# A change to a kernel

A Trainium2 kernel in raw Bass. Each change is traced through the code before it is run; then its result is given, and at the end why.

## The inputs

From the reference program:

~~~python
kernel_name = 'mk_decoder_preln_d1_seqx_r4_7cb0f6'
~~~

The reference program's inputs, by name, type and shape:

~~~text
x: float32 [2, 1024, 256]
ctx_768: float32 [2, 77, 192]
L0_attn_Wq: float32 [256, 256]
L0_attn_bq: float32 [256]
L0_attn_Wk: float32 [256, 256]
L0_attn_bk: float32 [256]
L0_attn_Wv: float32 [256, 256]
L0_attn_bv: float32 [256]
L0_attn_Wo: float32 [256, 256]
L0_attn_bo: float32 [256]
L0_attn_Wrf: float32 [1, 16, 16, 64]
L0_xattn_Wq: float32 [256, 256]
L0_xattn_bq: float32 [256]
L0_xattn_Wk: float32 [192, 256]
L0_xattn_bk: float32 [256]
L0_xattn_Wv: float32 [192, 256]
L0_xattn_bv: float32 [256]
L0_xattn_Wo: float32 [256, 256]
L0_xattn_bo: float32 [256]
L0_ffn_w_q: float32 [256, 512]
L0_ffn_w_k: float32 [256, 512]
L0_ffn_w_gate: float32 [256, 64]
L0_ffn_value_experts: float32 [8, 8, 256, 64]
L0_ffn_output_experts: float32 [8, 8, 64, 256]
~~~

## The kernel

This version passes the check below. Parts that the changes do not touch are left out, as marked.

~~~python
import concourse.bass as bass
from concourse import mybir
from contextlib import ExitStack
def decoder_layer(nc: bass.Bass, d, out: bass.AP):
    fp32 = mybir.dt.float32
    fp32r = mybir.dt.float32r
    bf16 = mybir.dt.bfloat16
    u32 = mybir.dt.uint32
    ALU = mybir.AluOpType
    ACT = mybir.ActivationFunctionType
    AX = mybir.AxisListType
    ACROSS_MAX = bass.bass_isa.ReduceOp.max
    P = 128
    B, S, D = d["x"].shape
    TT = S // P
    CH = 512
    NC = S // CH
    TC = CH // P
    DA = D // P
    HALF = P // 2
    H1, HD1, NF = 16, 16, 64
    V1W = HD1 + 1
    PAIRS1 = H1 // 2
    WIN = 3 * 2 * V1W
    EPS_LN = 1e-5
    H2, HD2 = 8, 32
    DCP, SKV = d["ctxT"].shape[0], d["ctxT"].shape[2] // B
    V2W = HD2 + 1
    K2 = H2 * SKV
    K2C = -(-K2 // P)
    K2L = K2 - (K2C - 1) * P
    FIRST2 = [c * P // SKV for c in range(K2C)]
    HEADS2 = [(min((c + 1) * P, K2) - 1) // SKV + 1 - FIRST2[c] for c in range(K2C)]
    WIDE2 = max(HEADS2) * V2W
    SCALE2 = float(HD2) ** -0.5
    H3, HD3, E3 = 8, 64, 8
    PAIRS3 = H3 // 2
    SCALE3 = float(HD3) ** -0.5
    HK = H3 * HD3
    G = H3 * E3
    BLOCKS = [(c, j) for c in range(NC) for j in range(TC * (c + 1))]
    NB = len(BLOCKS)
    NEP = E3 * PAIRS3
    RING = 4
    LAG = 2
    SLOTS = 2
    MASKS = 4
    SUMMED = [(0, 0), (0, 1), (0, 2), (1, 0), (0, 3), (1, 1), (1, 2), (1, 3)]
    SUMMED += [(e, p) for e in range(2, E3) for p in range(PAIRS3)]
    LAST_OF = {e: max(n for n, (x, _) in enumerate(SUMMED) if x == e) for e in range(E3)}
    GW = G + H3
    ctx = ExitStack()
    with ctx:
        def sb(name, shape, dt=fp32):
            return ctx.enter_context(nc.sbuf_tensor(name, shape, dt))
        X = sb("X", [P, B, TT, D])
        WkT, WqT, WvT, WoT = (sb(n, [P, DA, D]) for n in ("WkT", "WqT", "WvT", "WoT"))
        W0 = sb("W0", [P, DA, H1 // DA * NF])
        W2q, W2o = sb("W2q", [P, DA, D]), sb("W2o", [P, DA, D])
        Wg = sb("Wg", [P, DA, 96])
# ... lines 61 to 69 left out
        head_of = const[:, 2 * P:2 * P + 96]
# ... lines 71 to 86 left out
        REGION = 15960
        region = sb("region", [P, REGION])
        at = [0]
        def view(words):
            v = region[:, at[0]:at[0] + words]
            at[0] += words
            assert at[0] <= REGION, at
            return v
# ... lines 95 to 105 left out
        kk = phi_all.rearrange("p (a s) -> p a s", a=DA)
        V1_all = view((TT - 1) * H1 * V1W + (PAIRS1 - 1) * 2 * V1W + WIN)
        V1 = V1_all[:, 0:TT * H1 * V1W].rearrange("p (t h w) -> p t h w", t=TT, h=H1)
        mk_all = view(TT * H1)
        mk = mk_all.rearrange("p (t h) -> p t h", t=TT)
        ak_all = view(TT * H1)
        ak = ak_all.rearrange("p (t h) -> p t h", t=TT)
        ak_top = view(H1)
        k_max = view(H1)
# ... lines 115 to 117 left out
        cxT = view(2 * DA * P).rearrange("p (i a s) -> p i a s", i=2, a=DA)
        phT = view(2 * H1 * NF).rearrange("p (i n) -> p i n", i=2)
        at[0] = 0
        V3 = view(TT * PAIRS3 * 3 * HD3).rearrange("p (t a k) -> p t a k", t=TT, a=PAIRS3)
# ... lines 122 to 125 left out
        PT = view(RING * CH).rearrange("p (n s) -> p n s", n=RING)
        after = at[0]
# ... lines 128 to 144 left out
        hot_rows = nc.dram_tensor("hot_rows", (B, G, S), bf16, kind="Internal").ap()
        gate_rows = nc.dram_tensor("gate_rows", (B, H3, S), fp32, kind="Internal").ap()
        halves_kept = nc.dram_tensor("halves_kept", (2 * E3, 2, P, 4 * D), fp32, kind="Internal").ap()
        ps = ctx.enter_context(nc.psum_tensor("ps", [P, 8, CH], fp32))
        PER = dict(
            var_ready=3 * TT, rstd_ready=3 * TT, xn_ready=3 * TT, xnT_ps=3 * TT, xT_ready=3 * TT, bias_added=2 * TT,
            k_ps=2 * NC, k_sb=2 * NC, q_ps=2 * NC, q_sb=2 * NC, v_ps=TT, v_sb=TT, kk_sb=1, kk_ps=1,
            fk_ps=TT, mk_ready=DA * TT, fk_sub=TT, e_ready=TT, ak_top_ready=1, k_max_ready=1, ak_ready=1, w_ready=1, wv_ready=1,
            n_ps=2, n_blk=2 * PAIRS1, za_ps=1, n_ready=3,
            f_ps=2 * TT, top_ready=2 * TT * DA, f_sub=2 * TT, f_exp=2 * TT, fT_ps=2 * TT, fT_sb=2 * TT,
            num_ps=2 * TT, cx_ready=2 * TT, cxT_ps=2 * TT, cxT_sb=2 * TT, y_ps=2 * TT,
            q2_ps=2 * NC, q2_sb=2 * NC,
            gate_ps=NC, gate_exp=NC, g_ready=NC, gT_ps=1, gT_a=1,
            val_ps=TT * E3, val_a=TT, val_v=TT * (E3 - 1), v3_ready=TT + 1,
# ... lines 159 to 165 left out
        sem = {n: ctx.enter_context(nc.semaphore(n)) for n in PER}
        (const_in, cols_in, rows_in, kv_in, x_first, x_second, x_next, front_in, later_in, w3_in, expert_in,
         v2_placed, stored, cleared, blocks_clear, casts, w3_hi, w3_lo, c2k_ps, c2v_ps, c2k_sb, c2v_sb, dve_step) = (
            ctx.enter_context(nc.semaphore(n)) for n in (
# ... lines 170 to 172 left out
        rows_kept, gates_in = (ctx.enter_context(nc.semaphore(n)) for n in ("rows_kept", "gates_in"))
        mask_in = [ctx.enter_context(nc.semaphore(f"mask_in{i}")) for i in range(MASKS)]
        piece_kept, piece_in = ([ctx.enter_context(nc.semaphore(f"{n}{i}")) for i in range(SLOTS)]
                                for n in ("piece_kept", "piece_in"))
        block = ctx.enter_context(nc.Block())
        def until(eng, name, b, k):
            if b * PER[name] + k > 0:
                eng.wait_ge(sem[name], b * PER[name] + k)
        SETUP = 7
        LOADS_KV, LOADS_FRONT, LOADS_LATER = 5, 4, 4
        N1_RUNS = [(0, 1, 0), (1, PAIRS1 - 1, 2 * V1W), (PAIRS1 - 1, PAIRS1, 4 * V1W)]
        PIECES = 2 * E3
        V2_RUNS = [(h, max(h * SKV, c * P), min((h + 1) * SKV, (c + 1) * P), c)
                   for c in range(K2C) for h in range(FIRST2[c], FIRST2[c] + HEADS2[c])]
        SPLIT_AT = (3, 8)
        ROUND_AT = {(5, 4): 0, (5, 6): 1, (5, 8): 2, (5, 10): 3, (6, 6): 4, (7, 6): 5}
        PARTS = [(p, c * CH, (c + 1) * CH) for p in range(PAIRS3) for c in range(NC)]
        PARTS[-1:] = [(PAIRS3 - 1, CH, CH + CH // 2), (PAIRS3 - 1, CH + CH // 2, S)]
        STATS_AT = {3 * t + 2: t for t in range(TT)}
        APPLY_AT = {3 * t + 4: t for t in range(TT)}
        TURN_AT = {3 * t + 5: t for t in range(TT)}
        QUERIES_AT = {3: (0,), 4: (1,), 7: (2, 3)}
        OFFSET = (0, 10)
        VALUES_AT = OFFSET[1] + TT + 1
        LAST = VALUES_AT + TT
        GATES_AT, GATE_BANK = (VALUES_AT + 2, VALUES_AT + 5), (6, 5)
        SCORES = [(t, c) for t in range(TT) for c in range(t // TC + 1)]
        SCORES_AT = {3: (0, 1, 2), 4: (3, 4), 5: (5, 6), 6: (7, 8), 7: (9, 10), 8: (11,)}
        MAX_ROW_AT = 9
        PROJECT_AT = (3, 5, 7, 10)
        SUM_BANK = (3, 7)
        MAX_BANKS = 3
        max_bank = lambda h, m: ((4, 5, 7) if h == 0 else (0, 1, 2))[m % MAX_BANKS]
        PROJECT_FIRST, SCORES_FIRST = 4 * TT, 5 * TT + 4
        ENDS = [sum(TC * (k + 1) for k in range(c + 1)) for c in range(NC)]
        def row_bank(b, a, t):
            return 7 if a else 3 if b else 2 + t % 2
        def due(s, lag):
            return [(a, s - OFFSET[a] - lag) for a in range(2) if 0 <= s - OFFSET[a] - lag < TT]
        def piece_used(eng, b, q):
            if q < E3:
                until(eng, "val_ps", b, (q + 1) * TT)
            else:
                until(eng, "mo_used", b, LAST_OF[q - E3] + 1)
        def piece_here(eng, b, q):
            if b == 0 and q < E3:
                until(eng, "piece_lo", 0, q + 1)
            else:
                eng.wait_ge(piece_in[q % SLOTS], 32 * ((b * PIECES + q - E3) // SLOTS + 1))
# ... lines 222 to 249 left out
            def keep_rows(b):
                until(sp, "gT_a", b, 1)
                sp.dma_start(hot_rows[b], hot_T).then_inc(rows_kept, 16)
                sp.dma_start(gate_rows[b], gate_T).then_inc(rows_kept, 16)
            def fetch_piece(b, q):
                for half, w in enumerate((expert_hi, expert_lo)):
                    sp.dma_start(w[:, q % SLOTS, :].bitcast(fp32), halves_kept[q, half]
                                 ).then_inc(piece_in[q % SLOTS], 16)
            def fetch_mask(b, n):
                e, p = SUMMED[n]
                for i in range(2):
                    row = (2 * p + i) * E3 + e
                    sp.dma_start(masks[i * HALF:(i + 1) * HALF, n % MASKS, :],
                                 hot_rows[b, row:row + 1, :].broadcast_to([HALF, S])
                                 ).then_inc(mask_in[n % MASKS], 16)
# ... lines 265 to 313 left out
        def _(pool):
            cleared_so_far = [0]
            def clear(what, value):
                pool.memset(what, value).then_inc(cleared, 1)
                cleared_so_far[0] += 1
                pool.wait_ge(cleared, cleared_so_far[0])
            clear(minus_half[:, :], -0.5)
            def piece_low(b, q):
                g = b * PIECES + q
                until(pool, "piece_hi", b, q + 1)
                pool.tensor_tensor(expert_lo[:, g % SLOTS, :], expert[:, :],
                                   expert_hi[:, g % SLOTS, :].bitcast(fp32), ALU.subtract
                                   ).then_inc(sem["piece_lo"], 1)
                until(pool, "piece_lo", b, q + 1)
            def queries_low(b, h):
                i, own = h % 2, HALF * (h % 2)
                until(pool, "qq_ready", b, 2 * h + 1)
                if h >= 2:
                    until(pool, "st_ps", b, (h - 1) * NB)
                pool.tensor_tensor(qx[i][own:own + HALF, :], raw[own:own + HALF, 0, :],
                                   qq[i][own:own + HALF, :].bitcast(fp32), ALU.subtract
                                   ).then_inc(sem["qx_ready"], 1)
                until(pool, "qx_ready", b, h + 1)
            for b in range(B):
                def rstd_of(b, a, t):
                    until(pool, "var_ready", b, a * TT + t + 1)
                    pool.tensor_tensor(rstd[:, t % 2, :], ve[:, t % 2, :], minus_half[:, :],
                                       ALU.pow).then_inc(sem["rstd_ready"], 1)
                    until(pool, "rstd_ready", b, a * TT + t + 1)
                def add_bias(b, a, t):
                    until(pool, "xn_ready", b, a * TT + t + 1)
                    if b + a + t == 0:
                        pool.wait_ge(rows_in, 16)
                    pool.tensor_tensor(X[:, b, t, :], X[:, b, t, :], rows[:, 1 + a, :],
                                       ALU.add).then_inc(sem["bias_added"], 1)
                    until(pool, "bias_added", b, a * TT + t + 1)
                def norm_step(b, a, s):
                    if s < TT:
                        rstd_of(b, a, s)
                    if s and a < 2:
                        add_bias(b, a, s - 1)
# ... lines 355 to 374 left out
                until(pool, "ak_top_ready", b, 1)
                pool.partition_all_reduce(k_max, ak_top, P, ACROSS_MAX).then_inc(sem["k_max_ready"], 1)
                if b == 0:
                    for q in range(SLOTS):
# ... lines 379 to 389 left out
                for t in range(TT):
                    until(pool, "val_v", b, TT * (E3 - 2) + t + 1)
                    pool.tensor_tensor(V3_heads[:, t], V3_heads[:, t],
                                       gtop[:, t, :].rearrange("p (a i) -> p a i", i=2).unsqueeze(3)
                                       .broadcast_to([P, PAIRS3, 2, HD3]), ALU.mult).then_inc(sem["v3_ready"], 1)
                    until(pool, "v3_ready", b, t + 2)
                def outputs_low(k):
                    p, c0, c1 = PARTS[k]
                    until(pool, "o_round", b, k + 1)
                    pool.tensor_tensor(o_lo(p)[:, c0:c1], oT[:, p, c0:c1], o_lo(p)[:, c0:c1].bitcast(fp32),
                                       ALU.subtract).then_inc(sem["o_lo_ready"], 1)
                    until(pool, "o_lo_ready", b, k + 1)
                for h in range(H3):
# ... lines 403 to 418 left out
        def _(act):
            def copy(dst, src, name):
                act.activation(dst, src, ACT.Copy).then_inc(sem[name], 1)
            def norm_evac(b, a, t):
                until(act, "xnT_ps", b, a * TT + t + 1)
                if a == 2:
                    act.activation(wide_hi[:, :, t * P:(t + 1) * P],
                                   ps[:, 7, 0:D].rearrange("p (a s) -> p a s", a=DA), ACT.Copy)
                copy(xT[:, :, t * P:(t + 1) * P],
                     ps[:, row_bank(b, a, t), 0:D].rearrange("p (a s) -> p a s", a=DA), "xT_ready")
            def biased(dst, n, bank, col, ready, name, b):
                c, half = n // 2, n % 2
                until(act, ready, b, n + 1)
                act.activation(dst[:, half, c * CH:(c + 1) * CH], ps[:, bank + n % 2, :], ACT.Identity,
                               bias=cols[:, col + half:col + half + 1]).then_inc(sem[name], 1)
            def piece_high(b, q):
                g = b * PIECES + q
                act.wait_ge(expert_in, 16 * (g + 1))
                if SLOTS <= q < E3 + SLOTS:
                    piece_used(act, b, q - SLOTS)
                if q >= SLOTS:
                    act.wait_ge(piece_kept[q % SLOTS], 32 * (q // SLOTS))
                copy(expert_hi[:, g % SLOTS, :], expert[:, :], "piece_hi")
# ... lines 442 to 454 left out
            for b in range(B):
                for n in range(2 * NC):
                    biased(kqT, n, 2, 2, "k_ps", "k_sb", b)
                until(act, "k_sb", b, 2 * NC)
                act.activation(kk, kqT, ACT.Square).then_inc(sem["kk_sb"], 1)
                for t in range(TT):
                    for n in QUERIES_AT.get(t, ()):
                        biased(kqT, n, 7 - n % 2, 0, "q_ps", "q_sb", b)
                    until(act, "fk_sub", b, t + 1)
                    act.activation(E1[:, t, :], E1[:, t, :], ACT.Exp).then_inc(sem["e_ready"], 1)
                    if b == 0 and t in (1, 4):
                        i = t // 4
                        act.wait_ge(w3_in, 16 * (i + 1))
                        act.activation(W3_hi[:, i].rearrange("p a n -> p (a n)"), expert[:, :], ACT.Copy
                                       ).then_inc(w3_hi, 1)
                def gates(c):
                    until(act, "gate_ps", b, c + 1)
                    act.activation(g3[:, c * TC:(c + 1) * TC].rearrange("p t h e -> p (t h e)"),
                                   ps[:, GATE_BANK[c], 0:TC * G], ACT.Exp, scale=-1.0).then_inc(sem["gate_exp"], 1)
                until(act, "ak_ready", b, 1)
                act.activation(ak_all, ak_all, ACT.Exp).then_inc(sem["w_ready"], 1)
                for s in range(LAST):
                    if b == 0 and s in (2, 3):
                        piece_high(b, s - 2)
                    for a, t in due(s, 1):
                        until(act, "fT_ps", b, a * TT + t + 1)
                        if a + t == 0:
# ... lines 482 to 490 left out
                    for a, t in due(s, 0):
                        wide, scale = (H1 * NF, 1.0) if a == 0 else (K2, SCALE2)
                        until(act, "f_sub", b, a * TT + t + 1)
                        act.activation(phi[:, t % 2, 0:wide], phi[:, t % 2, 0:wide], ACT.Exp,
                                       scale=scale).then_inc(sem["f_exp"], 1)
                    for a, t in due(s, 3):
# ... lines 497 to 513 left out
                def qk_evac(p, n):
                    i, c = n // NC, n % NC
                    until(act, "qk_ps", b, p * 2 * NC + n + 1)
                    if p and n == 0:
                        until(act, "kst_ready", b, 4 * p)
                        until(act, "qx_ready", b, 2 * p)
                        until(act, "kx_ready", b, 2 * p)
                        until(act, "qq_ready", b, 4 * p)
                    act.activation(raw[:, i, c * CH:(c + 1) * CH], ps[:, 6, :], ACT.Copy,
                                   scale=(SCALE3, 1.0)[i]).then_inc(sem["qk_sb"], 1)
                def split(h, k):
                    i, own, oth = h % 2, HALF * (h % 2), HALF * (1 - h % 2)
                    if k == 0:
                        until(act, "qk_sb", b, (h // 2 + 1) * 2 * NC)
                        if h >= 2:
                            until(act, "st_ps", b, (h - 1) * NB)
                        copy(qq[i][own:own + HALF, :], raw[own:own + HALF, 0, :], "qq_ready")
                    elif k == 1:
                        copy(qq[i][oth:oth + HALF, :], raw[own:own + HALF, 0, :], "qq_ready")
                    else:
                        copy(kx[i][own:own + HALF, :], raw[own:own + HALF, 1, :], "kx_ready")
                def rounded(k):
                    p, c0, c1 = PARTS[k]
                    until(act, "oT_ready", b, k + 1)
                    copy(o_lo(p)[:, c0:c1], oT[:, p, c0:c1], "o_round")
                def spread_gates(p):
                    act.wait_ge(rows_kept, 32 * (b + 1))
                    until(act, "oT_ready", b, NC * p)
                    for i in range(2):
                        act.dma_start(gb[i * HALF:(i + 1) * HALF, :],
                                      gate_rows[b, 2 * p + i:2 * p + i + 1, :].broadcast_to([HALF, S])
                                      ).then_inc(gates_in, 16)
                def evacuate(h, c):
                    own, oth, cs = HALF * (h % 2), HALF * (1 - h % 2), slice(c * CH, (c + 1) * CH)
                    until(act, "av_used", b, h * NB + ENDS[c])
                    if h % 2 == 0 and h:
                        until(act, "oT_ready", b, (h // 2 - 1) * NC + c + 1)
                    copy(oT[own:own + HALF, h // 2, cs], ps[own:own + HALF, SUM_BANK[c], :], "o_sb")
                    copy(rden[own:own + HALF, cs], ps[oth:oth + HALF, SUM_BANK[c], :], "o_sb")
# ... lines 553 to 590 left out
        def _(dve):
            steps = [0]
            def step(ins):
                steps[0] += 1
                ins.then_inc(dve_step, 1)
                dve.wait_ge(dve_step, steps[0])
            def norm_stats(b, a, t):
                i = t % 2
                step(dve.bn_stats(st[:, i, :], X[:, b, t, :]))
                step(dve.bn_aggr(mv[:, i, :], st[:, i, :]))
                dve.tensor_scalar(ve[:, i, :], mv[:, i, 1:2], EPS_LN, None, ALU.add).then_inc(sem["var_ready"], 1)
            def norm_apply(b, a, t):
                i, idx = t % 2, a * TT + t
                x = X[:, b, t, :]
                until(dve, "rstd_ready", b, idx + 1)
                if idx >= 2:
                    until(dve, "xnT_ps", b, idx - 1)
                dve.tensor_scalar(xn[:, i, :], x, mv[:, i, 0:1], rstd[:, i, 0:1],
                                  ALU.subtract, ALU.mult).then_inc(sem["xn_ready"], 1)
            dve.memset(kblk[:, :, :, :], 0.0).then_inc(blocks_clear, 1)
            dve.memset(vblk[:, :, :, :], 0.0).then_inc(blocks_clear, 1)
# ... lines 612 to 622 left out
            dve.tensor_copy(neg[:, :, :], neg_f).then_inc(casts, 1)
            step(dve.memset(v2[:, :, :, HD2:V2W], 1.0))
            for bb in range(B):
                dve.wait_ge(c2v_ps, bb + 1)
                dve.tensor_tensor(v2[:, bb, :, 0:HD2],
                                  ps[0:SKV, 6 + bb, 0:D].rearrange("p (h k) -> p h k", h=H2),
                                  bv2[0:SKV].rearrange("p (h k) -> p h k", h=H2),
                                  ALU.add).then_inc(c2v_sb, 1)
            for b in range(B):
                step(dve.memset(V1_all, 1.0))
                for t in range(TT):
                    f = ps[:, 2 - 2 * (t % 2):4 - 2 * (t % 2), :].rearrange("p g (a h f) -> p a g h f", a=DA, f=NF)
                    m4 = mk[:, t, :].rearrange("p (a g h) -> p a g h", a=DA, g=2)
                    e4 = E1[:, t, :].rearrange("p (a g h f) -> p a g h f", a=DA, g=2, f=NF)
                    until(dve, "fk_ps", b, t + 1)
                    for a in range(DA):
                        dve.tensor_reduce(m4[:, a], f[:, a], AX.X, ALU.max).then_inc(sem["mk_ready"], 1)
                    for a in range(DA):
                        until(dve, "mk_ready", b, t * DA + a + 1)
                        last = dve.tensor_tensor(e4[:, a], f[:, a],
                                                 m4[:, a].unsqueeze(3).broadcast_to([P, 2, H1 // 4, NF]),
                                                 ALU.subtract)
                    last.then_inc(sem["fk_sub"], 1)
                    until(dve, "v_ps", b, t + 1)
                    dve.tensor_tensor(V1[:, t, :, 0:HD1],
                                      ps[:, 4 + t % 2, 0:D].rearrange("p (h k) -> p h k", h=H1),
                                      rows[:, 0, :].rearrange("p (h k) -> p h k", h=H1),
                                      ALU.add).then_inc(sem["v_sb"], 1)
                until(dve, "kk_ps", b, 1)
                step(dve.scalar_tensor_tensor(ak_all, ps[:, 6, 0:TT * H1], -0.5, mk_all, ALU.mult, ALU.add))
                dve.tensor_reduce(ak_top, ak.rearrange("p t h -> p h t"), AX.X, ALU.max
                                  ).then_inc(sem["ak_top_ready"], 1)
                def gates(c):
                    ts = slice(c * TC, (c + 1) * TC)
                    g3f = g3[:, ts].rearrange("p t h e -> p (t h e)")
                    g3c, gwc, onec, hotc, gt, gi = (v[:, ts] for v in (g3, gw, one, hot, gtop, gidx))
                    each = lambda v: v.unsqueeze(3).broadcast_to([P, TC, H3, E3])
                    until(dve, "gate_exp", b, c + 1)
                    step(dve.tensor_scalar(g3f, g3f, 1.0, None, ALU.add))
                    step(dve.reciprocal(g3f, g3f))
                    step(dve.tensor_reduce(gt, g3c, AX.X, ALU.max))
                    step(dve.tensor_tensor(onec, g3c, each(gt), ALU.is_equal))
                    step(dve.scalar_tensor_tensor(gwc.rearrange("p t h e -> p (t h) e"),
                                                  onec.rearrange("p t h e -> p (t h) e"), -float(E3),
                                                  iota_e.unsqueeze(1).broadcast_to([P, TC * H3, E3]),
                                                  ALU.mult, ALU.add))
                    step(dve.tensor_reduce(gi, gwc, AX.X, ALU.min))
                    dve.tensor_tensor(hotc, gwc, each(gi), ALU.is_equal).then_inc(sem["g_ready"], 1)
                until(dve, "k_max_ready", b, 1)
                dve.tensor_tensor(ak, ak, k_max.unsqueeze(1).broadcast_to([P, TT, H1]),
                                  ALU.subtract).then_inc(sem["ak_ready"], 1)
                until(dve, "w_ready", b, 1)
                dve.tensor_tensor(V1.rearrange("p t h w -> p (t h) w"), V1.rearrange("p t h w -> p (t h) w"),
                                  ak_all.unsqueeze(2).broadcast_to([P, TT * H1, V1W]),
                                  ALU.mult).then_inc(sem["wv_ready"], 1)
                for s in range(LAST):
                    if s - 2 in GATES_AT:
                        gates(GATES_AT.index(s - 2))
                    if s == 2:
                        until(dve, "za_ps", b, 1)
                        for k0, k1, w0 in N1_RUNS:
                            dens = N1w[:, k0:k1, w0 + HD1:w0 + 2 * V1W:V1W]
                            dve.tensor_tensor(dens, dens, ps[:, 6, 2 * k0:2 * k1].rearrange("p (a i) -> p a i", i=2),
                                              ALU.add).then_inc(sem["n_ready"], 1)
                    for a, t in due(s, 0):
                        i = t % 2
                        H = (H1, H2)[a]
                        until(dve, "f_ps", b, a * TT + t + 1)
                        F = (NF, SKV)[a]
# ... lines 692 to 694 left out
                        for q in range(DA):
                            dve.tensor_reduce(m[:, q], f[:, q], AX.X, ALU.max).then_inc(sem["top_ready"], 1)
                        if t >= 2:
                            until(dve, "fT_ps", b, a * TT + t - 1)
                        for q in range(DA):
                            until(dve, "top_ready", b, (a * TT + t) * DA + q + 1)
                            last = dve.tensor_tensor(o[:, q], f[:, q],
                                                     m[:, q].unsqueeze(3).broadcast_to([P, 2, H // 4, F]),
                                                     ALU.subtract)
                        last.then_inc(sem["f_sub"], 1)
                    if s == 1:
                        until(dve, "n_ps", b, 2)
                        until(dve, "windows_clear", b, 1)
                        for k in range(PAIRS1):
                            w0 = k * 2 * V1W - N1_at(k)
                            n1 = ps[:, 4 + k // 4, k % 4 * P:k % 4 * P + 2 * V1W]
                            dve.tensor_copy(N1w[0:HALF, k, w0:w0 + V1W], n1[0:HALF, 0:V1W]
                                            ).then_inc(sem["n_blk"], 1)
                            dve.tensor_copy(N1w[HALF:P, k, w0 + V1W:w0 + 2 * V1W], n1[HALF:P, V1W:2 * V1W]
                                            ).then_inc(sem["n_blk"], 1)
                    for a, t in due(s, 2):
                        i = t % 2
                        H, HD, W = (H1, HD1, V1W) if a == 0 else (H2, HD2, V2W)
# ... lines 718 to 722 left out
                        dve.tensor_tensor(cx[:, i, :].rearrange("p (h k) -> p h k", h=H), num[:, :, 0:HD],
                                          rc[:, i, 0:H].unsqueeze(2).broadcast_to([P, H, HD]),
                                          ALU.mult).then_inc(sem["cx_ready"], 1)
                    for a, t in due(s, 5):
                        norm_apply(b, a + 1, t)
                    for a, t in due(s, 7):
                        if a:
                            cs = slice(t * P, (t + 1) * P)
                            until(dve, "xT_ready", b, 2 * TT + t + 1)
                            dve.tensor_tensor(wide_lo[:, :, cs], xT[:, :, cs], wide_hi[:, :, cs].bitcast(fp32),
                                              ALU.subtract).then_inc(sem["x_lo"], 1)
                    for a, t in due(s, 4):
                        until(dve, "y_ps", b, a * TT + t + 1)
# ... lines 736 to 738 left out
                def split(h):
                    i, own, oth = h % 2, HALF * (h % 2), HALF * (1 - h % 2)
                    until(dve, "qk_sb", b, (h // 2 + 1) * 2 * NC)
                    if h >= 2:
                        until(dve, "st_ps", b, (h - 1) * NB)
                    dve.tensor_copy(kst[i][own:own + HALF, :], raw[own:own + HALF, 1, :]
                                    ).then_inc(sem["kst_ready"], 1)
                    until(dve, "kst_ready", b, 2 * h + 1)
                    dve.tensor_tensor(kst[i][oth:oth + HALF, :], raw[own:own + HALF, 1, :],
                                      kst[i][own:own + HALF, :].bitcast(fp32), ALU.subtract
                                      ).then_inc(sem["kst_ready"], 1)
                def maximum(h, m):
                    i, (t, c) = h % 2, SCORES[m]
                    if h >= 2 and m == 0:
                        until(dve, "mxT_ps", b, h - 1)
                    w, at_mx = min(CH, (t + 1) * P - c * CH), t + c * (TT - TC)
                    until(dve, "s_ps", b, h * NB + m + 1)
                    dve.tensor_reduce(mx[:, i, at_mx:at_mx + 1], ps[:, max_bank(h, m), 0:w], AX.X, ALU.max
                                      ).then_inc(sem["s_max"], 1)
                    if m == NB - 1:
                        until(dve, "s_max", b, (h + 1) * NB)
                        dve.tensor_tensor(mx[:, i, TC:TT], mx[:, i, TC:TT], mx[:, i, TT:NB], ALU.max
                                          ).then_inc(sem["tile_max"], 1)
                def max_row(h):
                    i, oth = h % 2, HALF * (1 - h % 2)
                    until(dve, "mxT_ps", b, h + 1)
                    if b == 0 and h < 2:
                        dve.wait_ge(cleared, SETUP)
                    dve.scalar_tensor_tensor(qx[i][oth:oth + TT, :].rearrange("p (t s) -> p t s", t=TT),
                                             ps[0:TT, 6, 0:P].unsqueeze(1).broadcast_to([TT, TT, P]), -1.0,
                                             ident[0:TT, 0:TT].unsqueeze(2).broadcast_to([TT, TT, P]),
                                             ALU.mult, ALU.mult).then_inc(sem["m_row"], 1)
                def inverted(k, c0, c1):
                    until(dve, "o_sb", b, 2 * (NC * (2 * PARTS[k][0] + 1) + c0 // CH + 1))
                    step(dve.reciprocal(rden[:, c0:c1], rden[:, c0:c1]))
                def weighted(k):
                    p, c0, c1 = PARTS[k]
                    cs = slice(c0, c1)
                    if c0 == 0:
                        dve.wait_ge(gates_in, 32 * (b * PAIRS3 + p + 1))
                    step(dve.tensor_tensor(rden[:, cs], rden[:, cs], gb[:, cs], ALU.mult))
                    dve.tensor_tensor(oT[:, p, cs], oT[:, p, cs], rden[:, cs], ALU.mult
                                      ).then_inc(sem["oT_ready"], 1)
                def normalise(k):
                    inverted(k, *PARTS[k][1:])
                    weighted(k)
# ... lines 785 to 812 left out
                def masked(n):
                    p, i = SUMMED[n][1], n % 2
                    dve.wait_ge(mask_in[n % MASKS], 32 * ((b * NEP + n) // MASKS + 1))
                    if n < 2:
                        until(dve, "st_ps", b, (H3 - 1 + n) * NB)
                    else:
                        until(dve, "mo_used", b, n - 1)
                    dve.tensor_tensor(kst[i][:, :], oT[:, p, :], masks[:, n % MASKS, :], ALU.mult
                                      ).then_inc(sem["mo_hi_ready"], 1)
                    until(dve, "o_lo_ready", b, min(NC * (p + 1), len(PARTS) - 1) + p // (PAIRS3 - 1))
                    dve.tensor_tensor(qq[i][:, :], o_lo(p).bitcast(fp32), masks[:, n % MASKS, :], ALU.mult
                                      ).then_inc(sem["mo_lo_ready"], 1)
# ... lines 825 to 836 left out
                for i in range(TC):
                    if i == 0:
                        until(dve, "mo_used", b, NEP)
                    dve.tensor_tensor(X[:, b, 2 * i:2 * i + 2, :],
                                      ps[:, 4 + i, :].rearrange("p (t n) -> p t n", t=2),
                                      X[:, b, 2 * i:2 * i + 2, :], ALU.add).then_inc(sem["out_ready"], 1)
        @block.tensor
        def _(pe):
            mm = pe.matmul
            def norm_transpose(b, a, t):
                idx = a * TT + t
                until(pe, "xn_ready", b, idx + 1)
                until(pe, "xT_ready", b, idx if b + a else idx - 1)
                for h in range(DA):
                    last = pe.transpose(ps[:, row_bank(b, a, t), h * P:(h + 1) * P],
                                        xn[:, t % 2, h * P:(h + 1) * P], ident)
                last.then_inc(sem["xnT_ps"], 1)
# ... lines 854 to 871 left out
            def projection(n, bank, w, name):
                c, half = n // 2, n % 2
                for i in range(DA):
                    last = mm(ps[:, bank + n % 2, :], w[:, i, half * P:(half + 1) * P],
                              xT[:, i, c * CH:(c + 1) * CH], start=(i == 0), stop=(i == DA - 1))
                last.then_inc(sem[name], 1)
            def cross_keys_values():
                pe.wait_ge(kv_in, 16 * LOADS_KV)
                for a in range(DA):
                    for i in range(2):
                        last = mm(ps[:, a, 0:B * SKV], W2k[:, i, a * P:(a + 1) * P], ctxT[:, i, :],
                                  start=(i == 0), stop=(i == 1))
                last.then_inc(c2k_ps, 1)
                for bb in range(B):
                    for i in range(2):
                        last = mm(ps[0:SKV, 6 + bb, 0:D], ctxT[:, i, bb * SKV:(bb + 1) * SKV], W2v[:, i, :],
                                  start=(i == 0), stop=(i == 1))
                    last.then_inc(c2v_ps, 1)
# ... lines 890 to 894 left out
            for b in range(B):
# ... lines 896 to 900 left out
                until(pe, "k_sb", b, 2 * NC)
                pe.wait_ge(c2k_sb, B)
                pe.wait_ge(c2v_sb, B)
                if b:
                    until(pe, "out_ready", b - 1, TC)
                for t in range(TT):
                    if t == 1:
                        until(pe, "kk_sb", b, 1)
                        for m in range(TT * DA):
                            last = mm(ps[:, 6, m * 8:m * 8 + 96], kk[:, m % DA, m // DA * P:(m // DA + 1) * P],
                                      head_of, start=(m == 0), stop=(m == TT * DA - 1), skip_group_check=True)
                        last.then_inc(sem["kk_ps"], 1)
                    if t >= 2:
                        until(pe, "fk_sub", b, t - 1)
                    for a in range(DA):
                        for g in range(2):
                            r, wide = slice(g * HALF, (g + 1) * HALF), CH // 2
                            last = mm(ps[:, 2 - 2 * (t % 2) + g, a * wide:(a + 1) * wide],
                                      kqT[r, a, t * P:(t + 1) * P], W0[r, a, g * wide:(g + 1) * wide],
                                      start=True, stop=True)
                    last.then_inc(sem["fk_ps"], 1)
                    if t >= 2:
                        until(pe, "v_sb", b, t - 1)
                    for i in range(DA):
                        last = mm(ps[:, 4 + t % 2, 0:D], xT[:, i, t * P:(t + 1) * P], WvT[:, i, :],
                                  start=(i == 0), stop=(i == DA - 1))
                    last.then_inc(sem["v_ps"], 1)
                    for n in QUERIES_AT.get(t, ()):
                        until(pe, "q_sb", b, n)
                        projection(n, 7 - n % 2, WqT, "q_ps")
                until(pe, "fk_sub", b, TT - 1)
                if b == 0:
                    pe.wait_ge(later_in, 16 * LOADS_LATER)
                def gates(c):
                    until(pe, "xT_ready", b, 2 * TT + (c + 1) * TC)
                    until(pe, "cx_ready", b, 2 * TT)
                    if c:
                        until(pe, "var_ready", b, 3 * TT)
                    for t in range(TC):
                        for i in range(DA):
                            last = mm(ps[:, GATE_BANK[c], t * G:t * G + 96],
                                      xT[:, i, (c * TC + t) * P:(c * TC + t + 1) * P], Wg[:, i, :],
                                      start=(t + i == 0), stop=(t == TC - 1 and i == DA - 1), skip_group_check=True)
                    last.then_inc(sem["gate_ps"], 1)
                for s in range(LAST):
                    for a, t in due(s, 0):
# ... lines 947 to 954 left out
                        for i in range(DA):
                            for g in range(2):
                                r, cols_of = slice(g * HALF, (g + 1) * HALF), slice(g * wide, (g + 1) * wide)
                                last = mm(ps[:, 2 + g, i * wide:(i + 1) * wide], kqT[r, i, t * P:(t + 1) * P],
                                          W0[r, i, cols_of] if a == 0 else kblk[r, b, i, cols_of],
                                          start=True, stop=True)
                        last.then_inc(sem["f_ps"], 1)
                    if s == 2:
                        until(pe, "n_blk", b, 2 * PAIRS1)
                        for k0, k1, w0 in N1_RUNS:
                            last = mm(ps[:, 6, 2 * k0:2 * k1], eps_blk,
                                      N1w[:, k0:k1, w0 + HD1:w0 + 2 * V1W:V1W], start=True, stop=True)
                        last.then_inc(sem["za_ps"], 1)
                    for a, t in due(s, 1):
                        until(pe, "f_exp", b, a * TT + t + 1)
                        until(pe, "fk_sub", b, TT)
                        until(pe, "fT_sb", b, a * TT + t)
                        for k in range((PAIRS1, K2C)[a]):
                            r = P if a == 0 else min(P, K2 - k * P)
                            last = pe.transpose(ps[0:r, k // TC, k % TC * P:(k % TC + 1) * P],
                                                phi[:, t % 2, k * P:k * P + r], ident)
                        last.then_inc(sem["fT_ps"], 1)
                    if s < 2:
                        until(pe, "e_ready", b, TT)
                        until(pe, "wv_ready", b, 1)
                        for p in range(s * PAIRS1 // 2, (s + 1) * PAIRS1 // 2):
                            for t in range(TT):
                                c0 = (t * PAIRS1 + p) * 2 * V1W
                                last = mm(ps[:, 4 + p // 4, p % 4 * P:p % 4 * P + WIN], E1[:, t, p * P:(p + 1) * P],
                                          V1_all[:, c0:c0 + WIN], start=(t == 0), stop=(t == TT - 1))
                        last.then_inc(sem["n_ps"], 1)
                    for a, t in due(s, 2):
# ... lines 987 to 991 left out
                        for k in range(chunks):
                            if a == 0:
                                w0, w, r, src = N1_at(k), WIN, P, N1w[:, k, :]
                            else:
                                w0, w, r = FIRST2[k] * V2W, HEADS2[k] * V2W, min(P, K2 - k * P)
                                src = vblk[0:r, b, k, 0:w]
                            last = mm(ps[:, 6, w0:w0 + w], phT[0:r, t % 2, k * P:(k + 1) * P], src,
                                      start=(k == 0), stop=(k == chunks - 1), skip_group_check=True)
                        last.then_inc(sem["num_ps"], 1)
                    for a, t in due(s, 3):
# ... lines 1002 to 1006 left out
                    for a, t in due(s, 4):
# ... lines 1008 to 1010 left out
                        for i in range(DA):
                            last = mm(ps[:, 5, 0:D], cxT[:, t % 2, i, :], (WoT, W2o)[a][:, i, :],
                                      start=(i == 0), stop=(i == DA - 1))
                        last.then_inc(sem["y_ps"], 1)
# ... lines 1015 to 1031 left out
                def project(p, n):
                    which, c = n // NC, n % NC
                    until(pe, "qk_sb", b, p * 2 * NC + n)
                    if n in (0, 2 * NC - 1) and p:
                        until(pe, "m_row", b, 2 * p - 1 + (n > 0))
                    parts = [(w, x, i) for i in range(DA)
                             for w, x in ((W3_hi, wide_hi), (W3_lo, wide_hi), (W3_hi, wide_lo))]
                    for k, (w, x, i) in enumerate(parts):
                        last = mm(ps[:, 6, :], w[:, which, i, p * P:(p + 1) * P], x[:, i, c * CH:(c + 1) * CH],
                                  start=(k == 0), stop=(k == len(parts) - 1))
                    last.then_inc(sem["qk_ps"], 1)
# ... lines 1043 to 1058 left out
                def max_rows(h):
                    until(pe, "tile_max", b, h + 1)
                    until(pe, "qk_sb", b, min((h + 1) // 2 + 1, PAIRS3) * 2 * NC - (h % 2 and h + 1 < H3))
                    pe.transpose(ps[0:TT, 6, 0:P], mx[:, h % 2, 0:TT], ident).then_inc(sem["mxT_ps"], 1)
# ... lines 1063 to 1142 left out
def kernel(x, ctx_768, L0_attn_Wq, L0_attn_bq, L0_attn_Wk, L0_attn_bk, L0_attn_Wv, L0_attn_bv, L0_attn_Wo,
# ... lines 1144 to 1149 left out
    P = 128
    arr = lambda a: np.asarray(a)
    def halves(w):
        w = arr(w)
        return w.reshape(w.shape[0] // P, P, -1).transpose(1, 0, 2)
    x, c = arr(x), arr(ctx_768)
    B, S, D = x.shape
    DC = c.shape[2]
    f = x.dtype
    wrf = arr(L0_attn_Wrf)[0]
    H1, HD1, NF = wrf.shape
# ... lines 1161 to 1164 left out
    E, H, _, K = ve.shape
# ... lines 1166 to 1170 left out
    TT = S // P
    const = np.concatenate([
        np.eye(P), np.where(r // NF == k // NF, 1e-6, 0.0),
        (r // HD1 == np.arange(96)[None, :]), (r % (H * E) == np.arange(H * E)[None, :]),
        np.tile(np.arange(E)[None, :], (P, 1))], axis=1).astype(f)
# ... lines 1176 to 1196 left out
    for name, a in data.items():
        a = np.ascontiguousarray(a)
        arrays[f"in_{name}"] = a
        d[name] = nc.dram_tensor(f"in_{name}", a.shape, mybir.dt.from_np(a.dtype), kind="ExternalInput").ap()
    out = nc.dram_tensor("out_0", (B, S, D), mybir.dt.from_np(x.dtype), kind="ExternalOutput").ap()
# ... lines 1202 to 1205 left out
~~~

## The check

Each version is built for the chip and then run in the instruction-level simulator with its race detector on. The run must end, and the outputs must be finite and agree with the reference within bounds. A version can fail by a data race, a semaphore race, a deadlock, NaN or inf, wrong values, a read of memory that it has not written, or a refusal by the build. The simulator fills memory that was never written with NaN and refuses most reads of bytes that still belong to an earlier tile. The race detector takes semaphore waits and drains, with what follows from them, as order. Queue order serves between TensorE's matmuls and transposes, except in the row-tile case below; on another engine it does not order a compute instruction's write after an earlier compute instruction's read, whatever the distance. It also counts as data races, when nothing orders them, two engines on one PSUM bank and 32-partition quadrant, reads included; two matmuls from different row tiles of one tiling mode into one bank and quadrant; and two Pool instructions in which different Q7 cores both read or both write the same 16 partitions, the cores being counted from each operand's start partition. A wait on an engine's compute instruction covers its earlier compute instructions. Most reads of SBUF or PSUM bytes last written under another tensor's name are refused, padding included.

## Change 1, to the kernel above

~~~diff
--- before.py
+++ after.py
@@ -22,6 +22,7 @@
     V1W = HD1 + 1
     PAIRS1 = H1 // 2
     WIN = 3 * 2 * V1W
+    FIRST_SUMS = H1 // 2 + 4
     EPS_LN = 1e-5
     H2, HD2 = 8, 32
     DCP, SKV = d["ctxT"].shape[0], d["ctxT"].shape[2] // B
@@ -149,7 +150,7 @@
         PER = dict(
             var_ready=3 * TT, rstd_ready=3 * TT, xn_ready=3 * TT, xnT_ps=3 * TT, xT_ready=3 * TT, bias_added=2 * TT,
             k_ps=2 * NC, k_sb=2 * NC, q_ps=2 * NC, q_sb=2 * NC, v_ps=TT, v_sb=TT, kk_sb=1, kk_ps=1,
-            fk_ps=TT, mk_ready=DA * TT, fk_sub=TT, e_ready=TT, ak_top_ready=1, k_max_ready=1, ak_ready=1, w_ready=1, wv_ready=1,
+            fk_ps=TT, mk_ready=DA * TT, fk_sub=TT, e_ready=TT, ak_top_ready=1, k_max_ready=1, ak_ready=1, w_ready=1, wv_ready=2, v_ones=2,
             n_ps=2, n_blk=2 * PAIRS1, za_ps=1, n_ready=3,
             f_ps=2 * TT, top_ready=2 * TT * DA, f_sub=2 * TT, f_exp=2 * TT, fT_ps=2 * TT, fT_sb=2 * TT,
             num_ps=2 * TT, cx_ready=2 * TT, cxT_ps=2 * TT, cxT_sb=2 * TT, y_ps=2 * TT,
@@ -191,6 +192,7 @@
         STATS_AT = {3 * t + 2: t for t in range(TT)}
         APPLY_AT = {3 * t + 4: t for t in range(TT)}
         TURN_AT = {3 * t + 5: t for t in range(TT)}
+        SQUARES_AT = {1: range(0, 2), 2: range(2, 6), 5: range(6, 10), 6: range(10, 14), 7: range(14, 16)}
         QUERIES_AT = {3: (0,), 4: (1,), 7: (2, 3)}
         OFFSET = (0, 10)
         VALUES_AT = OFFSET[1] + TT + 1
@@ -460,6 +462,9 @@
                 for t in range(TT):
                     for n in QUERIES_AT.get(t, ()):
                         biased(kqT, n, 7 - n % 2, 0, "q_ps", "q_sb", b)
+                    if t == TT - 1:
+                        until(act, "ak_ready", b, 1)
+                        act.activation(ak_all, ak_all, ACT.Exp).then_inc(sem["w_ready"], 1)
                     until(act, "fk_sub", b, t + 1)
                     act.activation(E1[:, t, :], E1[:, t, :], ACT.Exp).then_inc(sem["e_ready"], 1)
                     if b == 0 and t in (1, 4):
@@ -471,8 +476,6 @@
                     until(act, "gate_ps", b, c + 1)
                     act.activation(g3[:, c * TC:(c + 1) * TC].rearrange("p t h e -> p (t h e)"),
                                    ps[:, GATE_BANK[c], 0:TC * G], ACT.Exp, scale=-1.0).then_inc(sem["gate_exp"], 1)
-                until(act, "ak_ready", b, 1)
-                act.activation(ak_all, ak_all, ACT.Exp).then_inc(sem["w_ready"], 1)
                 for s in range(LAST):
                     if b == 0 and s in (2, 3):
                         piece_high(b, s - 2)
@@ -629,7 +632,13 @@
                                   bv2[0:SKV].rearrange("p (h k) -> p h k", h=H2),
                                   ALU.add).then_inc(c2v_sb, 1)
             for b in range(B):
-                step(dve.memset(V1_all, 1.0))
+                dve.memset(V1[:, :, :, HD1:V1W], 1.0).then_inc(sem["v_ones"], 1)
+                dve.memset(V1_all[:, TT * H1 * V1W:], 1.0).then_inc(sem["v_ones"], 1)
+                def key_weights():
+                    until(dve, "kk_ps", b, 1)
+                    step(dve.scalar_tensor_tensor(ak_all, ps[:, 6, 0:TT * H1], -0.5, mk_all, ALU.mult, ALU.add))
+                    dve.tensor_reduce(ak_top, ak.rearrange("p t h -> p h t"), AX.X, ALU.max
+                                      ).then_inc(sem["ak_top_ready"], 1)
                 for t in range(TT):
                     f = ps[:, 2 - 2 * (t % 2):4 - 2 * (t % 2), :].rearrange("p g (a h f) -> p a g h f", a=DA, f=NF)
                     m4 = mk[:, t, :].rearrange("p (a g h) -> p a g h", a=DA, g=2)
@@ -637,21 +646,24 @@
                     until(dve, "fk_ps", b, t + 1)
                     for a in range(DA):
                         dve.tensor_reduce(m4[:, a], f[:, a], AX.X, ALU.max).then_inc(sem["mk_ready"], 1)
+                    if t == TT - 1:
+                        until(dve, "mk_ready", b, TT * DA)
+                        key_weights()
                     for a in range(DA):
                         until(dve, "mk_ready", b, t * DA + a + 1)
                         last = dve.tensor_tensor(e4[:, a], f[:, a],
                                                  m4[:, a].unsqueeze(3).broadcast_to([P, 2, H1 // 4, NF]),
                                                  ALU.subtract)
                     last.then_inc(sem["fk_sub"], 1)
+                    if t == TT - 1:
+                        until(dve, "k_max_ready", b, 1)
+                        dve.tensor_tensor(ak, ak, k_max.unsqueeze(1).broadcast_to([P, TT, H1]),
+                                          ALU.subtract).then_inc(sem["ak_ready"], 1)
                     until(dve, "v_ps", b, t + 1)
                     dve.tensor_tensor(V1[:, t, :, 0:HD1],
                                       ps[:, 4 + t % 2, 0:D].rearrange("p (h k) -> p h k", h=H1),
                                       rows[:, 0, :].rearrange("p (h k) -> p h k", h=H1),
                                       ALU.add).then_inc(sem["v_sb"], 1)
-                until(dve, "kk_ps", b, 1)
-                step(dve.scalar_tensor_tensor(ak_all, ps[:, 6, 0:TT * H1], -0.5, mk_all, ALU.mult, ALU.add))
-                dve.tensor_reduce(ak_top, ak.rearrange("p t h -> p h t"), AX.X, ALU.max
-                                  ).then_inc(sem["ak_top_ready"], 1)
                 def gates(c):
                     ts = slice(c * TC, (c + 1) * TC)
                     g3f = g3[:, ts].rearrange("p t h e -> p (t h e)")
@@ -668,13 +680,13 @@
                                                   ALU.mult, ALU.add))
                     step(dve.tensor_reduce(gi, gwc, AX.X, ALU.min))
                     dve.tensor_tensor(hotc, gwc, each(gi), ALU.is_equal).then_inc(sem["g_ready"], 1)
-                until(dve, "k_max_ready", b, 1)
-                dve.tensor_tensor(ak, ak, k_max.unsqueeze(1).broadcast_to([P, TT, H1]),
-                                  ALU.subtract).then_inc(sem["ak_ready"], 1)
+                until(dve, "v_ones", b, 2)
+                until(dve, "v_sb", b, TT)
                 until(dve, "w_ready", b, 1)
-                dve.tensor_tensor(V1.rearrange("p t h w -> p (t h) w"), V1.rearrange("p t h w -> p (t h) w"),
-                                  ak_all.unsqueeze(2).broadcast_to([P, TT * H1, V1W]),
-                                  ALU.mult).then_inc(sem["wv_ready"], 1)
+                for hs in (slice(0, FIRST_SUMS), slice(FIRST_SUMS, H1)):
+                    dve.tensor_tensor(V1[:, :, hs, :], V1[:, :, hs, :],
+                                      ak[:, :, hs].unsqueeze(3).broadcast_to([P, TT, hs.stop - hs.start, V1W]),
+                                      ALU.mult).then_inc(sem["wv_ready"], 1)
                 for s in range(LAST):
                     if s - 2 in GATES_AT:
                         gates(GATES_AT.index(s - 2))
@@ -904,12 +916,6 @@
                 if b:
                     until(pe, "out_ready", b - 1, TC)
                 for t in range(TT):
-                    if t == 1:
-                        until(pe, "kk_sb", b, 1)
-                        for m in range(TT * DA):
-                            last = mm(ps[:, 6, m * 8:m * 8 + 96], kk[:, m % DA, m // DA * P:(m // DA + 1) * P],
-                                      head_of, start=(m == 0), stop=(m == TT * DA - 1), skip_group_check=True)
-                        last.then_inc(sem["kk_ps"], 1)
                     if t >= 2:
                         until(pe, "fk_sub", b, t - 1)
                     for a in range(DA):
@@ -925,6 +931,13 @@
                         last = mm(ps[:, 4 + t % 2, 0:D], xT[:, i, t * P:(t + 1) * P], WvT[:, i, :],
                                   start=(i == 0), stop=(i == DA - 1))
                     last.then_inc(sem["v_ps"], 1)
+                    if t == min(SQUARES_AT):
+                        until(pe, "kk_sb", b, 1)
+                    for m in SQUARES_AT.get(t, ()):
+                        last = mm(ps[:, 6, m * 8:m * 8 + 96], kk[:, m % DA, m // DA * P:(m // DA + 1) * P],
+                                  head_of, start=(m == 0), stop=(m == TT * DA - 1), skip_group_check=True)
+                    if t == max(SQUARES_AT):
+                        last.then_inc(sem["kk_ps"], 1)
                     for n in QUERIES_AT.get(t, ()):
                         until(pe, "q_sb", b, n)
                         projection(n, 7 - n % 2, WqT, "q_ps")
@@ -976,7 +989,7 @@
                         last.then_inc(sem["fT_ps"], 1)
                     if s < 2:
                         until(pe, "e_ready", b, TT)
-                        until(pe, "wv_ready", b, 1)
+                        until(pe, "wv_ready", b, s + 1)
                         for p in range(s * PAIRS1 // 2, (s + 1) * PAIRS1 // 2):
                             for t in range(TT):
                                 c0 = (t * PAIRS1 + p) * 2 * V1W
~~~

### Trace

1. Hunks in order.
 - `FIRST_SUMS = H1 // 2 + 4` = 12.
 - `PER`: `wv_ready` becomes 2, and `v_ones=2` adds one semaphore.
 - `SQUARES_AT` spreads m = 0..15 over t = 1, 2, 5, 6, 7.
 - ACT: the `ak_all` Exp moves to t = 7, ahead of the `fk_sub` wait.
 - DVE: the stepped `V1_all` memset becomes two memsets on `v_ones`. `key_weights` moves inside t = 7, and so does the `k_max` subtraction. The V1 multiply splits at head 12.
 - PE: the squares matmuls (bank 6, `kk`) are spread out, and the sums wait on `wv_ready` s + 1.

2. Sizes. SUM_BANK and GATE_BANK show NC = 2, so S = 1024 and TT = 8. WkT and the half-bank uses give D = 256 and DA = 2. V1W = 17, PAIRS1 = 8, WIN = 102. TT * DA = 16, and the ranges 0-1, 2-5, 6-9, 10-13, 14-15 cover every m once. `last` exists at t = 7, where `kk_ps` is incremented once, matching PER 1.

3. Does the stretched group in bank 6 survive interleaving? m = 0 starts on columns 0:96 and m = 15 ends on 120:216. Between them PE writes banks 0-3 (features), 4 and 5 (values) and the query bank. That last is `bank + n % 2` with bank = 7 - n % 2, which is 7 for n = 0..3. None of these is bank 6. The Trainium skill's PSUM page says a start clears bits over its own bank only and that a non-start matmul overwrites where the bit is clear and adds where it is set. Columns 96:104 at m = 1 are therefore overwritten with zeros, and m = 12 later adds its values there. The earlier cross-value use of bank 6 is closed by `pe.wait_ge(c2v_sb, B)`, and at b = 1 the prior batch by `until(pe, "out_ready", b - 1, TC)`.

4. Does `kk` stay intact until t = 7? It aliases `phi_all`. The printed writer of phi is the DVE feature subtraction at s = 0, after `f_ps`, and PE increments that after all squares. ACT overwrites kqT with queries from t = 3, but Square has already copied it: ACT's q evacuation waits `q_ps`, issued after PE's `kk_sb` wait at t = 1. Aliases in lines 95-104 are left out.

5. Could the DVE wait for `kk_ps` in t = 7 block PE? Before it, PE needs `fk_sub` 6 and `v_sb` 6, and DVE has finished seven of each. The squares precede the t = 7 queries, and those need `q_sb` 2 and 3. ACT supplies these from `q_ps` 2 and 3, ahead of its `ak_ready` wait. PE reaches `kk_ps`.

6. Could ACT's early `ak_ready` wait form a cycle? The chain is DVE `ak_top_ready`, Pool `k_max_ready`, DVE subtraction, `ak_ready`, ACT `w_ready`. DVE increments `fk_sub` 8 before its `k_max_ready` wait and needs no e_ready value there. ACT then does E1[7]. PE after t = 7 needs `fk_sub` 7. Pool's lines 355-374 before its `ak_top_ready` wait are left out. On the printed lines the chain ends.

7. Is `ak` ordered? `until(dve, "mk_ready", b, TT * DA)` covers all sixteen maxima read through mk_all. The scalar_tensor_tensor is stepped, so the ak_top reduce reads finished bytes. The in-place subtraction writes after that reduce's read through ak_top_ready and Pool's k_max_ready. Exp follows ak_ready, and the multiplies follow w_ready. At b = 1, ak is rewritten after DVE waited `n_ps` 2 in b = 0, and PE gave that only after wv_ready 2. The next Pool write of k_max follows ak_top_ready, which covers the earlier DVE read.

8. Is all of V1_all written? The buffer is 7*272 + 7*34 + 102 = 2244 words, and V1 takes 2176. The tail memset writes 68 words, column 16 of each head gets ones, and columns 0:16 come from the v_sb writes. The last window, p = 7, t = 7, starts at 63*34 = 2142 and ends at 2244, inside the written tail. Ones and values are disjoint bytes. DVE's multiply waits `v_ones` 2 and `v_sb` 8, so the unstepped memsets are ordered before it and, through wv_ready, before PE.

9. What did the removed step at the top of b = 1 also order? It covered earlier DVE work ahead of the first mk write and V1 write. The next DVE access is now behind `until(dve, "fk_ps", b, t + 1)`, and PE issues that after `out_ready` of b - 1, the last DVE instructions of b = 0. The two memsets touch a subset of the old memset's bytes, at a point reached only after the wait for `mo_used` NEP. DVE's own reads there lie ahead of products PE had to await. In b = 0 the preceding `step(dve.memset(v2...))` and c2v adds do not touch V1.

10. Does the split multiply race with PE? At s = 0, p = 0..3; pair 3 reads 102 words from (t*8 + 3)*34, which is heads 6..11 of the same t. The first multiply covers heads 0..11, while the second writes heads 12..15, words 204:272 of each t. These are disjoint. At s = 1, pairs 4..7 reach heads 12-15 and heads 0-3 of the next t, and PE waits wv_ready 2. For b = 1 the thresholds are 3 and 4, two increments per batch, all from DVE in order. `v_ones` reaches 4 likewise, after b = 0's wait for 2.

11. Are the operands legal? V1[:, :, hs, :] is [128, 8, 12, 17] and then [128, 8, 4, 17], three free dimensions with partitions in dim 0. The broadcast `ak` has the same shape with a last step of 0. The e4 subtraction already has three free dimensions with a broadcast. The memset has shape [128, 8, 16, 1]. SBUF does not grow, and every new DVE operand other than bank 6 is in SBUF fp32.

12. PSUM neighbours. DVE reads bank 6 after kk_ps, and PE's next printed write there is at s = 2 after `n_blk`, later in DVE order. The delayed e4 at t = 7 reads banks 0 and 1. PE's s = 0 features use banks 2 and 3, and fT into 0 and 1 waits `fk_sub` TT. Sums into bank 4 at s = 0 follow wv_ready 1, which implies v_sb 8, so bank 5 is free too.

13. Weighing: no printed line leads to a fault. The riskiest new access is PE's first-half windows while DVE scales heads 12..15. It is closed by FIRST_SUMS = 12 against pair 3's last head 11, together with `until(pe, "wv_ready", b, s + 1)`. What remains uncertain lies in the left-out Pool lines and views. The forecast is that the version passes.

Verdict before the run: it passes the check (chance of passing: 88 in 100).

### Result

The version passed the check. It also gave the right result on a Trainium2 chip.

## Why change 1 passed

A near version failed with a data race:

~~~text
RaceCondition: Single-core race (core 0)
READ(region) without proper synchronization with prior op WRITE(region) which is DVE instruction #86, but this READ is only synchronized with DVE instructions through #85.
Prior Instruction I-2609 : DVE TensorTensor out=[dt.float32@region_set+12424:[[15960, 128], [272, 8], [1, 136]]] in=[dt.float32@region_set+12424:[[15960, 128], [272, 8], [1, 136]], dt.float32@region_set+14668:[[15960, 128], [16, 8], [1, 8], [0, 17]]] op=AluOpType.mult  update:S[wv_ready]++1
[cut]
~~~

From that version to this one:

~~~diff
--- before.py
+++ after.py
@@ -23,4 +23,5 @@
     PAIRS1 = H1 // 2
     WIN = 3 * 2 * V1W
+    FIRST_SUMS = H1 // 2 + 4
     EPS_LN = 1e-5
     H2, HD2 = 8, 32
@@ -683,8 +684,7 @@
                 until(dve, "v_sb", b, TT)
                 until(dve, "w_ready", b, 1)
-                for i in range(2):
-                    hs = slice(i * H1 // 2, (i + 1) * H1 // 2)
+                for hs in (slice(0, FIRST_SUMS), slice(FIRST_SUMS, H1)):
                     dve.tensor_tensor(V1[:, :, hs, :], V1[:, :, hs, :],
-                                      ak[:, :, hs].unsqueeze(3).broadcast_to([P, TT, H1 // 2, V1W]),
+                                      ak[:, :, hs].unsqueeze(3).broadcast_to([P, TT, hs.stop - hs.start, V1W]),
                                       ALU.mult).then_inc(sem["wv_ready"], 1)
                 for s in range(LAST):
~~~

The rule comes from the message and the check: a READ of bytes that another engine's compute instruction wrote must be synchronized with that instruction, or with a later compute instruction or drain of the same engine. Each sum matmul reads `V1_all[:, c0:c0 + WIN]`. WIN is 102 words, six heads of 17, so pair p reads heads 2p to 2p + 5. At s = 0 the pairs are 0 to 3, and pair 3 ends at head 11. Only `until(pe, "wv_ready", b, s + 1)` with s = 0, that is the first multiply, stands before them. `FIRST_SUMS = H1 // 2 + 4` makes that multiply cover heads 0 to 11. The second writes 12 to 15, words 204:272 of each 272, and s = 1 waits for both.

The near version cut at head 8. Its message names DVE #86, a TensorTensor over 136 words per 272: heads 8 to 15, the second multiply. The READ knew DVE only through #85. The reader is not named. It is likely a s = 0 sum matmul, pair 2 (heads 4 to 9) being the first to touch head 8, and pair 3 reaching 11.

The printed DVE copies take only 0:34 of each window, so the extra columns feed no printed result. Harm from the near version on a chip was not run.

The trace in hindsight. The forecast was right. Step 10 decided it: pair 3's last head is 11, the second multiply starts at 12, and s = 1 waits for `wv_ready` 2. Step 4 is inexact: it calls the DVE subtraction the printed writer of phi, but ACT's Exp into `phi[:, t % 2, 0:wide]` is printed as a writer too. That Exp waits for `f_sub`, so the step's conclusion stands. Recounted: 2244 words in V1_all, a 68-word tail, last window 2142 to 2244, squares 0 to 15 once each. The pass settles for the checker the doubts in step 4 (aliases, and phi's view `o` in left-out lines), step 6 (Pool lines before `ak_top_ready`) and step 9 (reuse of the region across batches), all of which leaned on unprinted lines.

To carry over. When one producer step is split so that a consumer can start after the first part, bound the first part by the full width each consumer instruction reads, neighbours' columns it later discards included, and not by the items it is meant to compute.
